# A change to a kernel

A Trainium2 kernel in raw Bass. Each change is traced through the code before it is run; then its result is given, and at the end why.

## The inputs

From the reference program:

~~~python
kernel_name = 'mk_vit_tower_cls_d2_tok_img4096_r4_eeacc0'
~~~

The reference program's inputs, by name, type and shape:

~~~text
x: float32 [32, 128, 64, 2]
cls_tok: float32 [1, 1, 1024]
L0_tok_log_dt: float32 [128, 2]
L0_tok_Lambda: float32 [64, 2]
L0_attn_Wqk_w: float32 [256, 1024]
L0_attn_Wqk_b: float32 [256]
L0_attn_Wv_w: float32 [128, 1024]
L0_attn_Wv_b: float32 [128]
L0_attn_Wo_w: float32 [1024, 128]
L0_attn_Wo_b: float32 [1024]
L0_ffn_W_org: float32 [1024, 1024]
L0_ffn_lora_down: float32 [8, 1024, 64]
L0_ffn_lora_up: float32 [8, 64, 1024]
L0_ffn_lora_keys: float32 [8, 128]
L0_ffn_Wq: float32 [128, 1024]
L1_attn_eta: float32 [1]
L1_ffn_gamma: float32 [1024]
L1_ffn_beta: float32 [1024]
L1_ffn_w1: float32 [1024, 1024]
L1_ffn_b1: float32 [1024]
L1_ffn_w3: float32 [1024, 1024]
L1_ffn_b3: float32 [1024]
~~~

## The kernel

This version passes the check below. Parts that the changes do not touch are left out, as marked.

~~~python
from contextlib import ExitStack
import math
import concourse.bass as bass
from concourse import mybir
F32 = mybir.dt.float32
BF16 = mybir.dt.bfloat16
I32 = mybir.dt.int32
F16 = mybir.dt.float16
ALU = mybir.AluOpType
ACT = mybir.ActivationFunctionType
X = mybir.AxisListType.X
P = 128
B, T, N, D = 32, 128, 64, 1024
KT = D // P
HEADS, HD = 8, 16
KEYS = T + 1
EXPERTS, RANK = 8, 64
RT = EXPERTS * RANK // P
LN_EPS = 1e-5
MAGIC = 12582912.0
QMAX = 127.0
CHUNKS, WIDTH = 4, 256
GROUP = 8
# ... lines 24 to 26 left out
X_SCALE, W_TOP, U_SCALE = 256.0, 32000.0, 2.0 ** -10
# ... lines 28 to 36 left out
        if name not in self.found:
            self.found[name] = self.nc.alloc_semaphore(f"{self.phase}_{name}")
        return self.found[name]
def after(eng, sem, count):
    if not isinstance(count, int) or count > 0:
        eng.wait_ge(sem, count)
def capped(count):
# ... lines 44 to 62 stand in the diff
        def sb(name, shape, dt=F32):
            return ctx.enter_context(nc.sbuf_tensor(name, shape, dt))
        def ps(name, shape):
            return ctx.enter_context(nc.psum_tensor(name, shape, F32))
        W = sb("tok_w", [P, T, B])
        Wswap = sb("tok_wswap", [P, T, B])
        A1 = sb("tok_a1", [P, T, CHUNKS])
# ... lines 70 to 74 left out
        with ExitStack() as sub:
            def tmp(name, shape, dt=F32):
                return sub.enter_context(nc.sbuf_tensor(name, shape, dt))
# ... lines 78 to 91 left out
            pt = [sub.enter_context(nc.psum_tensor(f"tok_pt{i}", [P, 4, T], F32)) for i in range(2)]
            sub_s = Sems(nc, sub, "toks")
            with nc.Block() as block:
# ... lines 95 to 115 left out
                def _(pe):
                    pe.wait_ge(sub_s["ident"], 2)
                    pe.wait_ge(sub_s["xn"], 64)
                    for j in range(16):
# ... lines 120 to 123 left out
                        src = (xn if j < 8 else xs)
# ... lines 125 to 153 left out
                    def go(ins):
                        count[0] += 1
                        ins.then_inc(sub_s["dve"], 1)
                        dve.wait_ge(sub_s["dve"], count[0])
# ... lines 158 to 246 left out
        stage = [sb(f"tok_st{i}", [P, GROUP, WIDTH]) for i in range(2)]
# ... lines 248 to 294 left out
                def exps(i, turn, odd):
                    act.wait_ge(s["arg"], i + 1)
                    act.activation(arg[odd][:], arg[odd][:], ACT.Exp).then_inc(s["exp"], 1)
# ... lines 298 to 317 left out
                def store(i, turn, odd):
                    sp.wait_ge(s["staged"], i + 1)
                    for a in range(CHUNKS):
                        sp.dma_start(x0_dram[:, bass.ds(i * GROUP, GROUP), a * WIDTH:(a + 1) * WIDTH],
                                     stage[odd][a * B:(a + 1) * B]).then_inc(s[f"stored{odd}"], 16)
# ... lines 323 to 325 left out
def transpose_tile(pe, out, src, ident, rows=P):
    for kt in range(KT):
        last = pe.transpose(out[:, kt, :rows], src[:, kt * P:(kt + 1) * P], ident[:rows, :rows])
    return last
def norm_stats(dve, s, tag, done, src, st, mv, ve, tick):
    rows = src.shape[0]
    dve.bn_stats(st[:rows, 0, :], src[:, 0:D // 2])
    dve.bn_stats(st[:rows, 1, :], src[:, D // 2:D]).then_inc(s[tag + "_bn"], 1)
    dve.wait_ge(s[tag + "_bn"], done + 1)
    finish_stats(dve, s, tag, done, st, mv, ve, tick, rows)
def finish_stats(dve, s, tag, done, st, mv, ve, tick, rows=P):
# ... lines 337 to 339 left out
    dve.tensor_scalar(ve[:rows, :], mv[:rows, 1:2], LN_EPS, None, ALU.add).then_inc(s[tag + "_ve"], 1)
class Chain:
    def __init__(self, eng, sem):
        self.eng, self.sem, self.count = eng, sem, 0
# ... lines 344 to 347 left out
def weight_phase(nc, w, ident, dram):
    with ExitStack() as ctx:
        s = Sems(nc, ctx, "wt")
        def sb(name, shape, dt=F32):
            return ctx.enter_context(nc.sbuf_tensor(name, shape, dt))
        flat = [sb(f"wt_flat{i}", [P, D]) for i in range(5)]
        small = sb("wt_keys", [EXPERTS, P])
# ... lines 355 to 357 left out
        sc = {m: sb(f"wt_sc{m}", [P, 1]) for m in ("w1", "w3")}
# ... lines 359 to 365 left out
        tiles = [(dram["wqk"].rearrange("(h c) d -> h c d", c=2)[:, 0, :], w["wq"]),
                 (dram["wqk"].rearrange("(h c) d -> h c d", c=2)[:, 1, :], w["wk"]),
                 (dram["wv"], w["wv"]), (dram["wrouter"], w["wrouter"]),
                 (dram["wo"].rearrange("(t p) h -> p t h", p=P), w["wo"])]
        with nc.Block() as block:
            @block.sync
            def _(sp):
                def load(i, turn, odd):
                    after(sp, s["org_t"], i - 1)
                    after(sp, s["w3_q"], i - 1)
                    rows = bass.ds(i * P, P)
                    for m in ("org", "w1", "w3"):
                        sp.dma_start(raw[m, odd][:], dram[m][rows, :]).then_inc(s[f"raw{odd}"], 16)
# ... lines 379 to 476 left out
def attend_phase(nc, w, ident, carried, dram):
    with ExitStack() as ctx:
        def sb(name, shape, dt=F32):
            return ctx.enter_context(nc.sbuf_tensor("at_" + name, shape, dt))
        def ps(name, shape):
            return ctx.enter_context(nc.psum_tensor("at_" + name, shape, F32))
        SC = HD ** 0.5 * HEADS ** 0.5
        bo = sb("bo", [P, D])
        bv = sb("bv", [P, HEADS, HD])
        bqk = sb("bqk", [P, 2])
        mask = sb("mask", [P, HEADS])
        mhalf = sb("mhalf", [P, 1])
        qc = sb("qc", [P, 1])
        kc = sb("kc", [P, 1])
        vc = sb("vc", [P, HEADS, HD + 1])
        qcbd = sb("qcbd", [P, HEADS])
        kcbd = sb("kcbd", [P, HEADS])
        vall = sb("vall", [P, B, HD + 1, HEADS])
        sct = sb("sct", [P, B, HEADS])
        mean = sb("mean", [P, KT, B])
        st, mv, tick = sb("st", [P, 2, 6]), sb("mv", [P, 2]), sb("tick", [P, 1])
        ve, rstd = sb("ve", [P, 1]), sb("rstd", [P, 1])
        st1, mv1 = sb("st1", [P, 2, 6]), sb("mv1", [P, 2])
        ve1, rstd1 = sb("ve1", [P, 1]), sb("rstd1", [P, 1])
        ones = sb("ones", [P, 1])
# ... lines 502 to 511 stand in the diff
        qkv = ps("qkv", [P, 4, P])
        scores = ps("scores", [P, HEADS, P])
        small = ps("small", [P, 512])
        y = ps("y", [P, D])
# ... lines 516 to 521 stand in the diff
                    sp.dma_start(clsb[:], dram["cls"].rearrange("a b d -> (a b d)").partition_broadcast(P)).then_inc(s["cls"], 16)
                    sp.dma_start(bqk[:], dram["bqk"].rearrange("(h c) -> h c", c=2)).then_inc(s["in"], 16)
# ... lines 524 to 529 stand in the diff
                    pool.memset(mask[:], 1.0).then_inc(s["mask"], 1)
                    pool.wait_ge(s["mask"], 2)
                    pool.affine_select(out=mask[:], in_=mask[:], compare_op=ALU.is_ge, fill=0.0, base=0,
                                       pattern=[[-HD, HEADS]], channel_multiplier=1).then_inc(s["mask"], 1)
                    pool.wait_ge(s["mask"], 3)
                    pool.affine_select(out=mask[:], in_=mask[:], compare_op=ALU.is_ge, fill=0.0, base=HD - 1,
                                       pattern=[[HD, HEADS]], channel_multiplier=-1).then_inc(s["mask"], 1)
                    pool.wait_ge(s["ln_ve"], 1)
                    pool.tensor_tensor(rstd[:], ve[:], mhalf[:], ALU.pow).then_inc(s["rstd"], 1)
                @block.vector
                def _(dve):
# ... lines 541 to 550 left out
                    dve.tensor_scalar(xl[:], clsb[:], mv[:, 0:1], rstd[:], ALU.subtract, ALU.mult).then_inc(s["xl"], 1)
# ... lines 552 to 564 left out
                    dve.wait_ge(s["in"], 48)
                    dve.wait_ge(s["mask"], 4)
                    dve.wait_ge(s["ones"], 1)
                    dve.tensor_scalar(qc[:], qkv[:, 0, 0:1], bqk[:, 0:1], None, ALU.add)
                    dve.tensor_scalar(kc[:], qkv[:, 1, 0:1], bqk[:, 1:2], None, ALU.add)
                    dve.tensor_tensor(vc[:, :, 0:HD], qkv[:, 2, :].rearrange("p (h e) -> p h e", h=HEADS), bv[:],
                                      ALU.add).then_inc(s["c"], 1)
# ... lines 572 to 577 stand in the diff
                    pe.transpose(small[0:1, 0:P], wtop[:], ident[:]).then_inc(s["wrow"], 1)
                    pe.wait_ge(s["xl"], 1)
                    transpose_tile(pe, big, xl, ident).then_inc(s["t"], 1)
                    pe.wait_ge(s["wvec"], 1)
                    pe.matmul(small[:, 256:258], ones_row[:], wvec[:], start=True, stop=True).then_inc(s["wspread"], 1)
                    pe.wait_ge(s["xT"], 1)
                    for j, (name, swap) in enumerate((("wq", False), ("wk", False), ("wv", True))):
# ... lines 585 to 589 left out
                def _(act):
                    act.wait_ge(s["t"], 1)
                    act.activation(xT[:], big[:], ACT.Copy).then_inc(s["xT"], 1)
                    act.wait_ge(s["wscale"], 1)
                    act.activation(wpair[:, 0], w["wqkv"][:], ACT.Copy, scale=wscale[:, 0:1]).then_inc(s["whi"], 1)
        with ExitStack() as sub:
# ... lines 596 to 769 stand in the diff
                        dve.tensor_tensor(o2[:], small[:, 0:HEADS * (HD + 1)].rearrange("p (h e) -> p h e", h=HEADS),
                                          o1[:], ALU.add).then_inc(s["o2"], 1)
                        dve.wait_ge(s["o2"], b + 1)
                        dve.reciprocal(rs[:], o2[:, :, HD]).then_inc(s["rs"], 1)
# ... lines 774 to 832 stand in the diff
            s = Sems(nc, sub, "am")
            HB = T // HEADS
            z = sb2("z", [P, 2, KEYS])
            zs, zr = sb2("zs", [P, 2]), sb2("zr", [P, 2])
            ztop = sb2("ztop", [P, 2])
            ztmp = sb2("ztmp", [P, 2, KEYS])
            pc = sb2("pc", [P, 2, P])
# ... lines 840 to 847 left out
            x1c, t32 = (w["head"][:B, i, :] for i in range(2))
            xlc = sb2("xlc", [B, D])
            xlcT = sb2("xlcT", [P, KT, B])
            meanT = sb2("meanT", [P, KT, B])
            qr = sb2("qr", [P, B])
            sel = sb2("sel", [EXPERTS, RT, P])
# ... lines 854 to 860 stand in the diff
            top1, rtop = sb2("top1", [1, 3]), sb2("rtop", [1, 3])
            vec = sb2("vec", [1, 4])
            both, gdi, onesr = sb2("both", [1, 2]), sb2("gdi", [1, 1]), sb2("onesr", [1, P])
            with nc.Block() as block:
                @block.gpsimd
                def _(pool):
# ... lines 867 to 874 left out
                        pool.tensor_tensor(rstd[:B], ve[:B], mhalf[:B], ALU.pow).then_inc(s["rstd"], 1)
# ... lines 876 to 885 left out
                def _(pe):
# ... lines 887 to 910 left out
                    for half in range(2):
                        cols = slice(half * 512, half * 512 + 512)
# ... lines 913 to 926 left out
                    def base(half):
                        cols = slice(half * 512, half * 512 + 512)
# ... lines 929 to 946 left out
                    for half in range(2):
                        cols = slice(half * 512, half * 512 + 512)
# ... lines 949 to 961 left out
                @block.scalar
                def _(act):
                    act.wait_ge(s["zc"], 1)
                    for t in range(2):
                        last = act.activation(z[:, t, :], ztmp[:, t, :], ACT.Exp, accum_out=zs[:, t:t + 1])
                    last.then_inc(s["ze"], 1)
# ... lines 968 to 974 stand in the diff
                @block.vector
                def _(dve):
                    go = Chain(dve, s["dve"])
                    def largest(n):
                        first, end = FFN_PARTS[n]
                        dve.tensor_reduce(top[:, n:n + 1], w["raw"][:, first:end, :].rearrange("p s d -> p (s d)"),
# ... lines 981 to 999 left out
                    dve.tensor_copy(pcc[:].rearrange("p t r -> p (t r)"), y[0:1, 0:2 * P]).then_inc(s["pc"], 1)
# ... lines 1001 to 1035 left out
                    dve.tensor_copy(tick[:], ones[:]).then_inc(s["top"], 1)
# ... lines 1037 to 1062 left out
                    dve.tensor_copy(carried["scale"][:], scores[:, 4, 0:4])
def split_phase(nc, w, ident, carried, xc_dram):
    with ExitStack() as ctx:
        s = Sems(nc, ctx, "sp")
        def sb(name, shape, dt=F32):
            return ctx.enter_context(nc.sbuf_tensor("sp_" + name, shape, dt))
        scale = carried["scale"]
# ... lines 1070 to 1097 left out
def last_phase(nc, w, ident, carried, dram):
    with ExitStack() as ctx:
        def sb(name, shape, dt=F32):
            return ctx.enter_context(nc.sbuf_tensor("tw_" + name, shape, dt))
        def ps(name, shape, dt=F32):
            return ctx.enter_context(nc.psum_tensor("tw_" + name, shape, dt))
        rows = {n: sb("row_" + n, [P, D]) for n in ("gamma", "beta", "b1", "b3")}
        eta = sb("eta", [P, 1])
        mhalf = sb("mhalf", [P, 1])
        x1 = [sb(f"x1_{i}", [P, D]) for i in range(2)]
# ... lines 1108 to 1111 left out
        xT = [w["spare"][:, 0, :].bitcast(F16).rearrange("p (s k) -> p s k", k=P), sb("xT", [P, 2 * KT, P], F16)[:]]
# ... lines 1113 to 1118 left out
        qT, q2T = sb("qT", [P, KT, P], BF16), sb("q2T", [P, KT, P], BF16)
        st, mv, tick = sb("st", [P, 2, 6]), sb("mv", [P, 2]), sb("tick", [P, 1])
        st3, mv3 = sb("st3", [P, 2, 6]), sb("mv3", [P, 2])
        (ve, rstd, rp1, nbm, v3, s3, am, sx, inv, am2, sx2, inv2, low, rsum, rinv, es, gc) = (
            sb(n, [P, 1]) for n in ("ve", "rstd", "rp1", "nbm", "v3", "s3", "am", "sx", "inv", "am2", "sx2",
                                    "inv2", "low", "rsum", "rinv", "es", "gc"))
# ... lines 1125 to 1131 left out
        sums, pcc = sb("sums", [1, B]), sb("pcc", [1, B])
# ... lines 1133 to 1139 left out
        pt, turns = gram[:, 0:P], ubank[:].rearrange("p a b -> p (a b)")
# ... lines 1141 to 1168 left out
                    def load(b, turn, odd):
                        after(sp, s["x2_1"], b - 1)
                        sp.dma_start(x1[odd][:], dram["x1"][b]).then_inc(s[f"x1_{odd}"], 16)
# ... lines 1172 to 1192 left out
                    def store(b, turn, odd):
                        sp.wait_ge(s["o"], b + 1)
                        sp.dma_start(dram["out"][b, 1:, :] if isinstance(b, int) else
                                     dram["out"][bass.ds(b, 1), 1:, :].rearrange("a t d -> (a t) d"),
                                     ob[:]).then_inc(s["stored"], 16)
# ... lines 1198 to 1214 left out
                        def stage(b, turn, odd):
                            after(pe, s[f"x2_{half}"], b)
                            cols = slice(half * 512, half * 512 + 512)
                            for kt in range(first, end):
                                hi, lo = (w["pair"][:, kt, k, cols] for k in range(2))
                                pe.matmul(y[:, cols], xT[odd][:, kt, :], hi, start=(kt == 0), stop=False)
                                pe.matmul(y[:, cols], xT[odd][:, kt, :], lo, start=False, stop=False)
                                pe.matmul(y[:, cols], xT[odd][:, KT + kt, :], hi, start=False, stop=False)
# ... lines 1223 to 1242 left out
                    def turn_p(b, turn, odd):
                        pe.wait_ge(s["prob"], b + 1)
                        pe.wait_ge(s["pc3"], b + 1)
                        pe.wait_ge(s["um"], capped(b + 2))
                        pe.transpose(pt, prob[:, 0:P], ident[:]).then_inc(s["pt"], 1)
                        pe.transpose(turns[0:3, 0:P], pc3[:], ident[:])
                        pe.transpose(turns[0:1, P:2 * P], gc[:], ident[:]).then_inc(s["rowt"], 1)
# ... lines 1250 to 1297 left out
                    def high(b, turn, odd):
                        act.wait_ge(s["xm"], b + 1)
                        after(act, s["readt"], b)
                        after(act, s["xmT"], 16 * b)
                        act.activation(xmh, xm[:], ACT.Copy).then_inc(s["xmh"], 1)
# ... lines 1303 to 1310 left out
                    def exps(b, turn, odd):
                        act.activation(warm[:, 1:2], warm[:, 2:3], ACT.Exp)
                        act.wait_ge(s["low"], b + 1)
                        after(act, s["es"], b)
                        act.activation(prob[:], gram[:, 0:KEYS], ACT.Exp, bias=low[:], scale=-X_SCALE ** -2,
                                       accum_out=rsum[:])\
                           .then_inc(s["prob"], 1)
# ... lines 1318 to 1321 left out
                    def p_out(b, turn, odd):
                        act.wait_ge(s["pt"], b + 1)
                        act.activation(pTh[:], pt, ACT.Copy, scale=P_SCALE).then_inc(s["pTh"], 1)
# ... lines 1325 to 1345 left out
                        pool.tensor_tensor(rstd[:], ve[:], mhalf[:], ALU.pow).then_inc(s["rstd"], 1)
# ... lines 1347 to 1453 left out
                            dve.scalar_tensor_tensor(x2[:, cols], y[:, cols], carried["scale"][:, 3:4], x1[odd][:, cols],
                                                     ALU.mult, ALU.add).then_inc(s[f"x2_{half}"], 1)
# ... lines 1456 to 1556 left out
def tower_program(nc, x, cls_tok, log_dt, lam, wqk, bqk, wv, bv, wo, bo, worg, down, up, keys, wq, eta,
# ... lines 1558 to 1562 left out
    with ExitStack() as ctx:
        def sb(name, shape, dt=F32):
            return ctx.enter_context(nc.sbuf_tensor(name, shape, dt))
        ident = sb("ident", [P, P])
# ... lines 1567 to 1611 left out
~~~

## The check

Each version is built for the chip and then run in the instruction-level simulator with its race detector on. The run must end, and the outputs must be finite and agree with the reference within bounds. A version can fail by a data race, a semaphore race, a deadlock, NaN or inf, wrong values, a read of memory that it has not written, or a refusal by the build. The simulator fills memory that was never written with NaN and refuses most reads of bytes that still belong to an earlier tile. The race detector takes semaphore waits and drains, with what follows from them, as order. Queue order serves between TensorE's matmuls and transposes, except in the row-tile case below; on another engine it does not order a compute instruction's write after an earlier compute instruction's read, whatever the distance. It also counts as data races, when nothing orders them, two engines on one PSUM bank and 32-partition quadrant, reads included; two matmuls from different row tiles of one tiling mode into one bank and quadrant; and two Pool instructions in which different Q7 cores both read or both write the same 16 partitions, the cores being counted from each operand's start partition. A wait on an engine's compute instruction covers its earlier compute instructions. Most reads of SBUF or PSUM bytes last written under another tensor's name are refused, padding included.

## Change 1, to the kernel above

~~~diff
--- before.py
+++ after.py
@@ -44,19 +44,19 @@
     return min(count, B) if isinstance(count, int) else count
 def spread(ap, axis, shape):
     return ap.unsqueeze(axis).to_broadcast(shape)
-def pipeline(eng, stages, head, tail, total=B):
+def pipeline(eng, stages, head, tail, total=B, unroll=2):
     offsets = [offset for _, offset in stages]
-    def step(turn, odd, static):
+    def step(turn, k, static):
         for stage, offset in stages:
-            if not static or 0 <= 2 * turn + odd + offset < total:
-                stage(2 * turn + odd + offset, turn + (odd + offset) // 2, (odd + offset) % 2)
+            if not static or 0 <= unroll * turn + k + offset < total:
+                stage(unroll * turn + k + offset, turn + (k + offset) // unroll, (k + offset) % unroll)
     for i in range(-max(offsets), head):
-        step(i // 2, i % 2, True)
-    with eng.Fori(head // 2, tail // 2) as turn:
-        step(turn, 0, False)
-        step(turn, 1, False)
+        step(i // unroll, i % unroll, True)
+    with eng.Fori(head // unroll, tail // unroll) as turn:
+        for k in range(unroll):
+            step(turn, k, False)
     for i in range(tail, total - min(offsets)):
-        step(i // 2, i % 2, True)
+        step(i // unroll, i % unroll, True)
 def token_phase(nc, x, log_dt, lam_in, x0_dram, ident):
     with ExitStack() as ctx:
         s = Sems(nc, ctx, "tok")
@@ -502,10 +502,11 @@
         xl = sb("xl", [P, D])
         xT = sb("xT", [P, KT, P])
         pair16 = xT[:].rearrange("p a b -> p (a b)").bitcast(F16).rearrange("p (k a b) -> p k a b", k=2, a=KT)
-        xTh, xTl = pair16[:, 0], pair16[:, 1]
+        eo, kus, kb = sb("eo", [P, 2]), sb("kus", [P, 2]), sb("kb", [P, 2])
+        bo3, ones3 = sb("bo3", [3, D], BF16), sb("ones3", [3, P], BF16)
         wpair = sb("wpair", [P, 2, 3, KT, P], F16)
         unscale = sb("unscale", [P, 1])
-        mone, nb1 = sb("mone", [P, 1]), sb("nb1", [P, 1])
+        mone = sb("mone", [P, 1])
         wtop, wm, wvec = sb("wtop", [P, 1]), sb("wm", [1, 1]), sb("wvec", [1, 2])
         ones_row, wscale = sb("ones_row", [1, P]), sb("wscale", [P, 2])
         big = ps("big", [P, KT, P])
@@ -516,6 +517,8 @@
         with ExitStack() as sub:
             s = Sems(nc, sub, "ac")
             clsb = sub.enter_context(nc.sbuf_tensor("at_clsb", [P, D], F32))
+            piece = sub.enter_context(nc.sbuf_tensor("at_piece", [1, 3, D], BF16))
+            rest = sub.enter_context(nc.sbuf_tensor("at_rest", [1, D], F32))
             with nc.Block() as block:
                 @block.sync
                 def _(sp):
@@ -524,6 +527,10 @@
                     sp.dma_start(bv[:].rearrange("p h e -> p (h e)"), dram["bv"].partition_broadcast(P)).then_inc(s["in"], 16)
                     sp.dma_start(bo[:], dram["bo"].partition_broadcast(P)).then_inc(s["in"], 16)
                     sp.wait_ge(s["in"], 48)
+                    sp.wait_ge(s["pieces"], 1)
+                    for k in range(3):
+                        sp.dma_start(bo3[k:k + 1, :], piece[:, k, :]).then_inc(s["bo3"], 16)
+                    sp.wait_ge(s["bo3"], 48)
                 @block.gpsimd
                 def _(pool):
                     pool.memset(mhalf[:], -0.5).then_inc(s["mask"], 1)
@@ -572,6 +579,15 @@
                     dve.wait_ge(s["c"], 1)
                     dve.tensor_scalar(qcbd[:], mask[:], qc[:], None, ALU.mult)
                     dve.tensor_scalar(kcbd[:], mask[:], kc[:], None, ALU.mult)
+                    dve.memset(ones3[:], 1.0)
+                    go(dve.tensor_reduce(eo[:], mask[:].rearrange("p (a b) -> p b a", b=2), X, ALU.add))
+                    dve.tensor_scalar(kus[:], eo[:], unscale[:], None, ALU.mult)
+                    dve.tensor_scalar(kb[:], eo[:], bqk[:, 1:2], None, ALU.mult)
+                    go(dve.tensor_copy(piece[:, 0, :], bo[0:1, :]))
+                    go(dve.tensor_tensor(rest[:], bo[0:1, :], piece[:, 0, :], ALU.subtract))
+                    go(dve.tensor_copy(piece[:, 1, :], rest[:]))
+                    go(dve.tensor_tensor(rest[:], rest[:], piece[:, 1, :], ALU.subtract))
+                    dve.tensor_copy(piece[:, 2, :], rest[:]).then_inc(s["pieces"], 1)
                 @block.tensor
                 def _(pe):
                     pe.wait_ge(s["wtop"], 1)
@@ -596,174 +612,214 @@
             def sb2(name, shape, dt=F32):
                 return sub.enter_context(nc.sbuf_tensor("at_" + name, shape, dt))
             s = Sems(nc, sub, "at")
-            x0, xb = ([w["down"][:, 4 * n + 2 * i:4 * n + 2 * i + 2, :].rearrange("p a b -> p (a b)") for i in range(2)]
-                      for n in range(2))
+            RING = 4
+            x0 = [w["down"][:, 2 * k:2 * k + 2, :].rearrange("p a b -> p (a b)") for k in range(RING)]
             x1 = [w["up"][:, i, :] for i in range(2)]
             xl1 = w["up"][:, 2, :]
-            kbd = w["up"][:, 3, :].rearrange("p (h k) -> p h k", h=HEADS)
+            xp = w["up"][:, 3, :].bitcast(F16)
+            xh, xlow = xp[:, 0:D], xp[:, D:2 * D]
+            xTh, xTl = pair16[:, 0], pair16[:, 1]
             p = [sb2(f"p_{i}", [P, HEADS, KEYS]) for i in range(2)]
-            qT, kT = sb2("qT", [P, P]), sb2("kT", [P, P])
-            top, top2 = sb2("top", [P, HEADS]), sb2("top2", [P, HEADS])
+            qT = sb2("qT", [P, P])
+            kEO = sb2("kEO", [P, 2, P])
+            top, top2, ntop = sb2("top", [P, HEADS]), sb2("top2", [P, HEADS]), sb2("ntop", [P, HEADS])
             pT = sb2("pT", [P, HEADS, P])
             o1, o2 = sb2("o1", [P, HEADS, HD + 1]), sb2("o2", [P, HEADS, HD + 1])
             rs, rstd8 = sb2("rs", [P, HEADS]), sb2("rstd8", [P, 1])
             rstd18 = sb2("rstd18", [P, 1])
             xl1h, xl1l = ([w["head"][:, i, :].bitcast(F16)[:, k * D:(k + 1) * D] for i in range(2)] for k in range(2))
             ones16 = sb2("ones16", [P, 1], F16)
-            nb0, xscale = sb2("nb0", [P, 1]), sb2("xscale", [P, 1])
+            nb0, nb1 = sb2("nb0", [P, 1]), sb2("nb1", [P, 1])
             ao, aoT = sb2("ao", [P, P]), sb2("aoT", [P, P])
+            def stats(dve, tag, done, src, st, mv, ve):
+                dve.bn_stats(st[:, 0, :], src[:, 0:D // 2])
+                dve.bn_stats(st[:, 1, :], src[:, D // 2:D]).then_inc(s[tag + "_bn"], 1)
+                dve.wait_ge(s[tag + "_bn"], done + 1)
+                dve.memset(tick[:], 0.0)
+                dve.bn_aggr(mv[:], st[:]).then_inc(s[tag + "_mv"], 1)
+                dve.wait_ge(s[tag + "_mv"], done + 1)
+                dve.tensor_scalar(ve[:], mv[:, 1:2], LN_EPS, X_SCALE ** -2, ALU.add, ALU.mult).then_inc(s[tag + "_ve"], 1)
             with nc.Block() as block:
                 @block.sync
                 def _(sp):
-                    def load(b, turn, odd):
-                        after(sp, s["xl"], b - 1)
-                        after(sp, s["xb"], b - 1)
-                        sp.dma_start(x0[odd][:], dram["x0"][b]).then_inc(s[f"x0_{odd}"], 16)
-                    def store(b, turn, odd):
+                    def load(b, turn, k):
+                        after(sp, s["x1"], b - 3)
+                        sp.dma_start(x0[k][:], dram["x0"][b]).then_inc(s[f"x0_{k}"], 16)
+                    def turn_h(b, turn, k):
+                        sp.wait_ge(s["ones16"], 1)
+                        sp.wait_ge(s["xh"], b + 1)
+                        sp.wait_ge(s["xT_free"], b + 1)
+                        sp.dma_start_transpose(xTh, xh).then_inc(s["xTh"], 16)
+                    def turn_l(b, turn, k):
+                        sp.wait_ge(s["ones16"], 1)
+                        sp.wait_ge(s["xlow"], b + 1)
+                        sp.dma_start_transpose(xTl, xlow).then_inc(s["xTl"], 16)
+                    def store(b, turn, k):
                         sp.wait_ge(s["x1"], b + 1)
-                        sp.dma_start(dram["x1"][b], x1[odd][:]).then_inc(s[f"stored{odd}"], 16)
-                    def store_pair(b, turn, odd):
+                        sp.dma_start(dram["x1"][b], x1[k % 2][:]).then_inc(s[f"stored{k % 2}"], 16)
+                    def store_pair(b, turn, k):
                         sp.wait_ge(s["xl1l"], b + 1)
-                        sp.dma_start(dram["xp"][b], w["head"][:, odd, :].bitcast(F16)).then_inc(s[f"paired{odd}"], 16)
-                    pipeline(sp, [(load, 2), (store_pair, -3), (store, -2)], 6, 28)
+                        sp.dma_start(dram["xp"][b], w["head"][:, k % 2, :].bitcast(F16)).then_inc(s[f"paired{k % 2}"], 16)
+                    pipeline(sp, [(store, -2), (load, 2), (turn_h, 1), (turn_l, 1), (store_pair, -2)], 8, 28, unroll=RING)
                     for odd in range(2):
                         sp.wait_ge(s[f"stored{odd}"], 16 * (B // 2))
                         sp.wait_ge(s[f"paired{odd}"], 16 * (B // 2))
                 @block.tensor
                 def _(pe):
-                    def turn_x(b, turn, odd):
-                        pe.wait_ge(s["xl"], b + 1)
-                        after(pe, s["pT"], b - 1)
-                        transpose_tile(pe, big, xl, ident).then_inc(s["t"], 1)
-                    def values(b, turn, odd):
+                    def project(b, turn, k):
+                        pe.wait_ge(s["xTh"], 16 * (b + 1))
+                        pe.wait_ge(s["xTl"], 16 * (b + 1))
+                        after(pe, s["kv"], b)
+                        after(pe, s["mean"], b - 3)
+                        for j, swap in enumerate((False, False, True)):
+                            for kt in range(KT):
+                                wh, wl = wpair[:, 0, j, kt, :], wpair[:, 1, j, kt, :]
+                                xhi, xlo = xTh[:, kt, :], xTl[:, kt, :]
+                                products = ((xhi, wh), (xhi, wl), (xlo, wh)) if swap else ((wh, xhi), (wh, xlo), (wl, xhi))
+                                for n, (l, r) in enumerate(products):
+                                    last = pe.matmul(qkv[:, j, :], l, r, start=(kt == 0 and n == 0),
+                                                     stop=(kt == KT - 1 and n == 2))
+                        last.then_inc(s["qkv"], 1)
+                    def turn_p(b, turn, k):
+                        pe.wait_ge(s["p"], b + 1)
+                        after(pe, s["pT"], b)
+                        for h in range(HEADS):
+                            last = pe.transpose(big[:, h, :], p[k % 2][:, h, 0:P], ident[:])
+                        last.then_inc(s["pt"], 1)
+                    def pairs(b, part):
+                        for parity in range(2):
+                            for g in (part, part + 2):
+                                rows = slice(32 * g, 32 * g + 32)
+                                last = pe.matmul(scores[:, 2 * g + parity, :], qT[rows, :], kEO[rows, parity, :],
+                                                 start=True, stop=True)
+                        last.then_inc(s[f"s{part}"], 1)
+                    def score0(b, turn, k):
+                        pe.wait_ge(s["kv"], b + 1)
+                        after(pe, s["p"], b)
+                        pairs(b, 0)
+                        pe.matmul(small[:, 256:256 + HEADS], qT[:], kcbd[:], start=True, stop=True)
+                        for parity in range(2):
+                            last = pe.matmul(small[:, 264:264 + HEADS], kEO[:, parity, :], qcbd[:], start=(parity == 0),
+                                             stop=(parity == 1))
+                        last.then_inc(s["sc"], 1)
+                    def score1(b, turn, k):
+                        pe.wait_ge(s["s0"], b + 1)
+                        pairs(b, 1)
+                    def values(b, turn, k):
                         pe.wait_ge(s["pT"], b + 1)
                         for h in range(HEADS):
                             last = pe.matmul(small[:, h * (HD + 1):(h + 1) * (HD + 1)], pT[:, h, :],
                                              vall[:, bass.ds(b, 1), :, h].rearrange("p a e -> p (a e)"),
                                              start=True, stop=True)
                         last.then_inc(s["pv"], 1)
-                    def project(b, turn, odd):
-                        pe.wait_ge(s["xT"], b + 1)
-                        after(pe, s["kv"], b)
-                        after(pe, s["mean"], b - 3)
-                        for j, swap in enumerate((False, False, True)):
-                            for kt in range(KT):
-                                wh, wl = wpair[:, 0, j, kt, :], wpair[:, 1, j, kt, :]
-                                xh, xlow = xTh[:, kt, :], xTl[:, kt, :]
-                                products = ((xh, wh), (xh, wl), (xlow, wh)) if swap else ((wh, xh), (wh, xlow), (wl, xh))
-                                for n, (l, r) in enumerate(products):
-                                    last = pe.matmul(qkv[:, j, :], l, r, start=(kt == 0 and n == 0),
-                                                     stop=(kt == KT - 1 and n == 2))
-                        last.then_inc(s["qkv"], 1)
-                    def turn_o(b, turn, odd):
-                        pe.wait_ge(s["ao"], b + 1)
-                        after(pe, s["mean"], b - 2)
-                        pe.transpose(qkv[:, 3, :], ao[:], ident[:]).then_inc(s["aot"], 1)
-                    def mean_x(b, turn, odd):
+                    def mean_x(b, turn, k):
                         pe.wait_ge(s["xl1l"], b + 1)
+                        pe.wait_ge(s["kv"], capped(b + 4))
                         after(pe, s["mean"], b)
-                        pe.wait_ge(s["aoT"], capped(b + 3))
                         for kt in range(KT):
                             cols = slice(kt * P, (kt + 1) * P)
-                            pe.matmul(qkv[:, 3, kt:kt + 1], xl1h[odd][:, cols], ones16[:], start=True, stop=False)
-                            last = pe.matmul(qkv[:, 3, kt:kt + 1], xl1l[odd][:, cols], ones16[:], start=False, stop=True)
+                            pe.matmul(qkv[:, 3, kt:kt + 1], xl1h[k % 2][:, cols], ones16[:], start=True, stop=False)
+                            last = pe.matmul(qkv[:, 3, kt:kt + 1], xl1l[k % 2][:, cols], ones16[:], start=False, stop=True)
                         last.then_inc(s["meant"], 1)
-                    def score(b, turn, odd):
-                        after(pe, s["sm1"], b)
-                        for half in range(2):
-                            pe.wait_ge(s[f"kbd{half}"], b + 1)
-                            heads = slice(half * 4, half * 4 + 4)
-                            pe.matmul(scores[:, heads, :], qT[:], kbd[:, heads, :], start=True, stop=True)\
-                              .then_inc(s[f"s{half}"], 1)
-                        after(pe, s["o2"], b)
-                        pe.matmul(small[:, 256:256 + HEADS], qT[:], kcbd[:], start=True, stop=True)
-                        last = pe.matmul(small[:, 264:264 + HEADS], kT[:], qcbd[:], start=True, stop=True)
-                        last.then_inc(s["sc"], 1)
-                    def out_project(b, turn, odd):
+                    def turn_o(b, turn, k):
+                        pe.wait_ge(s["ao"], b + 1)
+                        after(pe, s["x1"], b)
+                        pe.transpose(y[:, 0:P], ao[:], ident[:]).then_inc(s["aot"], 1)
+                    def out_project(b, turn, k):
                         pe.wait_ge(s["aoT"], b + 1)
-                        after(pe, s["x1"], b)
                         for half in range(2):
                             cols = slice(half * 512, half * 512 + 512)
-                            last = pe.matmul(y[:, cols], aoT[:], w["wo"][:, cols], start=True, stop=True)
+                            pe.matmul(y[:, cols], aoT[:], w["wo"][:, cols], start=True, stop=False)
+                            last = pe.matmul(y[:, cols], ones3[:], bo3[:, cols], start=False, stop=True)
                         last.then_inc(s["y"], 1)
-                    def turn_p(b, turn, odd):
-                        pe.wait_ge(s["xT"], capped(b + 2))
-                        for h in range(HEADS):
-                            if h % 4 == 0:
-                                pe.wait_ge(s[f"p{h // 4}"], b + 1)
-                            last = pe.transpose(big[:, h, :], p[odd][:, h, 0:P], ident[:])
-                        last.then_inc(s["pt"], 1)
                     pe.wait_ge(s["ones16"], 1)
-                    pipeline(pe, [(project, 0), (values, -1), (score, 0), (turn_o, -1), (turn_x, 1), (mean_x, -3),
-                                  (out_project, -1), (turn_p, 0)], 6, 28)
+                    pipeline(pe, [(project, 0), (turn_p, -1), (mean_x, -3), (score0, 0), (values, -1), (score1, 0), (turn_o, -1),
+                                  (out_project, -1)], 8, 28, unroll=RING)
                 @block.scalar
                 def _(act):
-                    def x_out(b, turn, odd):
-                        act.wait_ge(s["t"], b + 1)
-                        act.activation(xTh, big[:], ACT.Copy).then_inc(s["xTh"], 1)
-                    def norm_x(b, turn, odd):
+                    def norm_x(b, turn, k):
                         act.wait_ge(s["nb0"], b + 1)
-                        after(act, s["t"], b)
-                        act.activation(xl[:], x0[odd][:], ACT.Identity, bias=nb0[:], scale=rstd8[:]).then_inc(s["xl"], 1)
-                    def norm_1(b, turn, odd):
+                        after(act, s["xlow"], b)
+                        act.activation(xl[:], x0[k][:], ACT.Identity, bias=nb0[:], scale=rstd8[:]).then_inc(s["xl"], 1)
+                    def high(b, turn, k):
+                        act.wait_ge(s["xl"], b + 1)
+                        after(act, s["xTh"], 16 * b)
+                        act.activation(xh, xl[:], ACT.Copy).then_inc(s["xh"], 1)
+                    def p_out(b, turn, k):
+                        act.wait_ge(s["pt"], b + 1)
+                        after(act, s["pv"], b)
+                        act.activation(pT[:], big[:], ACT.Copy).then_inc(s["pT"], 1)
+                    def norm_1(b, turn, k):
                         act.wait_ge(s["nb1"], b + 1)
                         after(act, s["xl1l"], b)
-                        act.activation(xl1[:], x1[odd][:], ACT.Identity, bias=nb1[:], scale=rstd18[:]).then_inc(s["xl1"], 1)
-                    def high_1(b, turn, odd):
+                        act.activation(xl1[:], x1[k % 2][:], ACT.Identity, bias=nb1[:], scale=rstd18[:]).then_inc(s["xl1"], 1)
+                    def high_1(b, turn, k):
                         act.wait_ge(s["xl1"], b + 1)
                         after(act, s["meant"], b - 1)
-                        after(act, s[f"paired{odd}"], 16 * turn)
-                        act.activation(xl1h[odd], xl1[:], ACT.Copy).then_inc(s["xl1h"], 1)
-                    def o_out(b, turn, odd):
+                        after(act, s[f"paired{k % 2}"], 32 * turn + 16 * (k // 2))
+                        act.activation(xl1h[k % 2], xl1[:], ACT.Copy).then_inc(s["xl1h"], 1)
+                    def o_out(b, turn, k):
                         act.wait_ge(s["aot"], b + 1)
-                        act.activation(aoT[:], qkv[:, 3, :], ACT.Copy).then_inc(s["aoT"], 1)
-                    def exps(b, turn, odd):
-                        for half in range(2):
-                            act.wait_ge(s[f"sm{half}"], b + 1)
-                            heads = slice(half * 4, half * 4 + 4)
-                            act.activation(p[odd][:, heads, :], p[odd][:, heads, :], ACT.Exp).then_inc(s[f"p{half}"], 1)
-                    def p_out(b, turn, odd):
-                        act.wait_ge(s["pt"], b + 1)
-                        act.activation(pT[:], big[:], ACT.Copy).then_inc(s["pT"], 1)
-                    pipeline(act, [(norm_x, 1), (norm_1, -2), (high_1, -2), (o_out, -1), (x_out, 1), (exps, 0), (p_out, 0)], 6, 28)
+                        act.activation(aoT[:], y[:, 0:P], ACT.Copy).then_inc(s["aoT"], 1)
+                    def exps(b, turn, k):
+                        act.wait_ge(s["ntop"], b + 1)
+                        act.activation(p[k % 2][:, :, T], p[k % 2][:, :, T], ACT.Exp).then_inc(s["pc"], 1)
+                        for h in range(HEADS):
+                            last = act.activation(p[k % 2][:, h, 0:P], scores[:, h, :], ACT.Exp, bias=ntop[:, h:h + 1])
+                        last.then_inc(s["p"], 1)
+                    pipeline(act, [(norm_x, 1), (high, 1), (p_out, -1), (norm_1, -2), (high_1, -2), (o_out, -1), (exps, 0)],
+                             8, 28, unroll=RING)
                 @block.gpsimd
                 def _(pool):
-                    def pow0(b, turn, odd):
+                    def pow1(b, turn, k):
+                        pool.wait_ge(s["l1_ve"], b + 1)
+                        after(pool, s["xl1"], b)
+                        pool.tensor_tensor(rstd18[:], ve1[:], mhalf[:], ALU.pow).then_inc(s["rstd18"], 1)
+                        pool.wait_ge(s["rstd18"], b + 1)
+                        pool.tensor_tensor(nb1[:], mv1[:, 0:1], rstd18[:], ALU.mult).then_inc(s["nb1p"], 1)
+                        pool.wait_ge(s["nb1p"], b + 1)
+                        pool.tensor_tensor(nb1[:], nb1[:], mone[:], ALU.mult).then_inc(s["nb1"], 1)
+                    def low_1(b, turn, k):
+                        pool.wait_ge(s["xl1h"], b + 1)
+                        pool.tensor_tensor(xl1l[k % 2], xl1, xl1h[k % 2], ALU.subtract).then_inc(s["xl1l"], 1)
+                    def pow0(b, turn, k):
                         pool.wait_ge(s["ln_ve"], b + 1)
                         after(pool, s["xl"], b)
-                        pool.tensor_tensor(rstd[:], ve[:], mhalf[:], ALU.pow).then_inc(s["rstd"], 1)
-                        pool.wait_ge(s["rstd"], b + 1)
-                        pool.tensor_tensor(rstd8[:], rstd[:], xscale[:], ALU.mult).then_inc(s["rstd8"], 1)
+                        pool.tensor_tensor(rstd8[:], ve[:], mhalf[:], ALU.pow).then_inc(s["rstd8"], 1)
                         pool.wait_ge(s["rstd8"], b + 1)
                         pool.tensor_tensor(nb0[:], mv[:, 0:1], rstd8[:], ALU.mult).then_inc(s["nb0p"], 1)
                         pool.wait_ge(s["nb0p"], b + 1)
                         pool.tensor_tensor(nb0[:], nb0[:], mone[:], ALU.mult).then_inc(s["nb0"], 1)
-                    def pow1(b, turn, odd):
-                        pool.wait_ge(s["l1_ve"], b + 1)
-                        after(pool, s["xl1"], b)
-                        pool.tensor_tensor(rstd1[:], ve1[:], mhalf[:], ALU.pow).then_inc(s["rstd1"], 1)
-                        pool.wait_ge(s["rstd1"], b + 1)
-                        pool.tensor_tensor(rstd18[:], rstd1[:], xscale[:], ALU.mult).then_inc(s["rstd18"], 1)
-                        pool.wait_ge(s["rstd18"], b + 1)
-                        pool.tensor_tensor(nb1[:], mv1[:, 0:1], rstd18[:], ALU.mult).then_inc(s["nb1p"], 1)
-                        pool.wait_ge(s["nb1p"], b + 1)
-                        pool.tensor_tensor(nb1[:], nb1[:], mone[:], ALU.mult).then_inc(s["nb1"], 1)
-                    def low_1(b, turn, odd):
-                        pool.wait_ge(s["xl1h"], b + 1)
-                        pool.tensor_tensor(xl1l[odd], xl1, xl1h[odd], ALU.subtract).then_inc(s["xl1l"], 1)
-                    def bias(b, turn, odd):
-                        pool.wait_ge(s[f"x0_{odd}"], 16 * (turn + 1))
-                        after(pool, s["x1"], b - 1)
-                        pool.tensor_tensor(xb[odd][:], x0[odd][:], bo[:], ALU.add).then_inc(s["xb"], 1)
-                    pool.memset(xscale[:], X_SCALE).then_inc(s["xscale"], 1)
-                    pool.wait_ge(s["xscale"], 1)
-                    pipeline(pool, [(pow0, 1), (pow1, -2), (bias, 0), (low_1, -2)], 6, 28)
+                    pipeline(pool, [(pow1, -2), (low_1, -2), (pow0, 2)], 8, 28, unroll=RING)
                 @block.vector
                 def _(dve):
                     dve.memset(ones16[:], 1.0).then_inc(s["ones16"], 1)
-                    def norm_o(b, turn, odd):
-                        dve.wait_ge(s["p1"], b + 1)
-                        dve.tensor_tensor(o1[:], spread(p[odd][:, :, T], 2, [P, HEADS, HD + 1]), vc[:],
+                    dve.memset(tick[:], 0.0).then_inc(s["xT_free"], 1)
+                    def residual(b, turn, k):
+                        dve.wait_ge(s["y"], b + 1)
+                        after(dve, s[f"stored{k % 2}"], 32 * turn + 16 * (k // 2))
+                        dve.tensor_tensor(x1[k % 2][:], y[:], x0[k][:], ALU.add).then_inc(s["x1"], 1)
+                        dve.wait_ge(s["x1"], b + 1)
+                        after(dve, s["nb1"], b)
+                        stats(dve, "l1", b, x1[k % 2], st1, mv1, ve1)
+                    def keys(b, turn, k):
+                        dve.wait_ge(s["qkv"], b + 1)
+                        after(dve, s["s1"], b)
+                        dve.tensor_scalar(qT[:], qkv[:, 0, :], unscale[:], bqk[:, 0:1], ALU.mult, ALU.add)\
+                           .then_inc(s["xT_free"], 1)
+                        for parity in range(2):
+                            dve.tensor_scalar(kEO[:, parity, :], qkv[:, 1, :], kus[:, parity:parity + 1],
+                                              kb[:, parity:parity + 1], ALU.mult, ALU.add)
+                        dve.scalar_tensor_tensor(vall[:, bass.ds(b, 1), 0:HD, :].rearrange("p a e h -> p h (a e)"),
+                                                 qkv[:, 2, :].rearrange("p (h e) -> p h e", h=HEADS), unscale[:], bv[:],
+                                                 ALU.mult, ALU.add).then_inc(s["kv"], 1)
+                    def x_low(b, turn, k):
+                        dve.wait_ge(s["xh"], b + 1)
+                        after(dve, s["xTl"], 16 * b)
+                        dve.tensor_tensor(xlow, xl[:], xh, ALU.subtract).then_inc(s["xlow"], 1)
+                    def norm_o(b, turn, k):
+                        dve.wait_ge(s["pc"], b + 1)
+                        dve.tensor_tensor(o1[:], spread(p[k % 2][:, :, T], 2, [P, HEADS, HD + 1]), vc[:],
                                           ALU.mult).then_inc(s["o1"], 1)
                         dve.wait_ge(s["pv"], b + 1)
                         dve.wait_ge(s["o1"], b + 1)
@@ -774,59 +830,29 @@
                         dve.wait_ge(s["rs"], b + 1)
                         dve.scalar_tensor_tensor(ao[:].rearrange("p (h e) -> p h e", h=HEADS), o2[:, :, 0:HD], 1.0 / SC,
                                                  spread(rs[:], 2, [P, HEADS, HD]), ALU.mult, ALU.mult).then_inc(s["ao"], 1)
-                    def keys(b, turn, odd):
-                        dve.wait_ge(s["qkv"], b + 1)
-                        dve.tensor_scalar(kT[:], qkv[:, 1, :], unscale[:], bqk[:, 1:2], ALU.mult, ALU.add).then_inc(s["kT"], 1)
-                        dve.tensor_scalar(qT[:], qkv[:, 0, :], unscale[:], bqk[:, 0:1], ALU.mult, ALU.add)
-                        dve.wait_ge(s["kT"], b + 1)
-                        full = [P, HEADS // 2, P]
-                        for half in range(2):
-                            heads = slice(half * 4, half * 4 + 4)
-                            dve.tensor_tensor(kbd[:, heads, :], spread(kT[:], 1, full), spread(mask[:, heads], 2, full),
-                                              ALU.mult).then_inc(s[f"kbd{half}"], 1)
-                        dve.scalar_tensor_tensor(vall[:, bass.ds(b, 1), 0:HD, :].rearrange("p a e h -> p h (a e)"),
-                                                 qkv[:, 2, :].rearrange("p (h e) -> p h e", h=HEADS), unscale[:], bv[:],
-                                                 ALU.mult, ALU.add).then_inc(s["kv"], 1)
-                    def mean_out(b, turn, odd):
+                    def softmax(b, turn, k):
+                        dve.wait_ge(s["s1"], b + 1)
+                        dve.tensor_reduce(top[:, 0:4], scores[:, 0:4, :], X, ALU.max)
+                        dve.tensor_reduce(top[:, 4:8], scores[:, 4:8, :], X, ALU.max).then_inc(s["top"], 1)
+                        dve.wait_ge(s["sc"], b + 1)
+                        dve.tensor_scalar(sct[:, bass.ds(b, 1), :].rearrange("p a h -> p (a h)"),
+                                          small[:, 264:264 + HEADS], 1.0, None, ALU.mult)
+                        dve.wait_ge(s["top"], b + 1)
+                        dve.tensor_tensor(top2[:], small[:, 256:256 + HEADS], top[:], ALU.max).then_inc(s["top2"], 1)
+                        dve.wait_ge(s["top2"], b + 1)
+                        after(dve, s["p"], b)
+                        dve.tensor_tensor(p[k % 2][:, :, T], small[:, 256:256 + HEADS], top2[:], ALU.subtract).then_inc(s["spc"], 1)
+                        dve.tensor_scalar(ntop[:], top2[:], -1.0, None, ALU.mult).then_inc(s["ntop"], 1)
+                    def norm_a(b, turn, k):
+                        dve.wait_ge(s[f"x0_{k}"], 16 * (turn + 1))
+                        after(dve, s["nb0"], b)
+                        stats(dve, "ln", b, x0[k], st, mv, ve)
+                    def mean_out(b, turn, k):
                         dve.wait_ge(s["meant"], b + 1)
                         dve.tensor_scalar(mean[:, :, bass.ds(b, 1)], qkv[:, 3, 0:KT].unsqueeze(2), 1.0 / X_SCALE, None, ALU.mult)\
                            .then_inc(s["mean"], 1)
-                    def softmax(b, turn, odd):
-                        for half in range(2):
-                            dve.wait_ge(s[f"s{half}"], b + 1)
-                            heads = slice(half * 4, half * 4 + 4)
-                            last = dve.tensor_reduce(top[:, heads], scores[:, heads, :], X, ALU.max)
-                        last.then_inc(s["top"], 1)
-                        dve.wait_ge(s["top"], b + 1)
-                        dve.wait_ge(s["sc"], b + 1)
-                        dve.tensor_tensor(top2[:], small[:, 256:256 + HEADS], top[:], ALU.max).then_inc(s["top2"], 1)
-                        dve.tensor_scalar(sct[:, bass.ds(b, 1), :].rearrange("p a h -> p (a h)"),
-                                          small[:, 264:264 + HEADS], 1.0, None, ALU.mult)
-                        dve.wait_ge(s["top2"], b + 1)
-                        after(dve, s["pt"], b - 1)
-                        dve.tensor_tensor(p[odd][:, :, T], small[:, 256:256 + HEADS], top2[:], ALU.subtract)
-                        for half in range(2):
-                            heads = slice(half * 4, half * 4 + 4)
-                            dve.tensor_tensor(p[odd][:, heads, 0:P], scores[:, heads, :],
-                                              spread(top2[:, heads], 2, [P, HEADS // 2, P]), ALU.subtract)\
-                               .then_inc(s[f"sm{half}"], 1)
-                    def norm_a(b, turn, odd):
-                        dve.wait_ge(s[f"x0_{odd}"], 16 * (turn + 1))
-                        after(dve, s["nb0"], b)
-                        norm_stats(dve, s, "ln", b, x0[odd][:], st, mv, ve, tick)
-                    def residual(b, turn, odd):
-                        dve.wait_ge(s["y"], b + 1)
-                        dve.wait_ge(s["xb"], b + 1)
-                        after(dve, s[f"stored{odd}"], 16 * turn)
-                        dve.tensor_tensor(x1[odd][:], y[:], xb[odd][:], ALU.add).then_inc(s["x1"], 1)
-                        dve.wait_ge(s["x1"], b + 1)
-                        after(dve, s["nb1"], b)
-                        norm_stats(dve, s, "l1", b, x1[odd][:], st1, mv1, ve1, tick)
-                    def x_low(b, turn, odd):
-                        dve.wait_ge(s["xTh"], b + 1)
-                        dve.tensor_tensor(xTl, big[:], xTh, ALU.subtract).then_inc(s["xT"], 1)
-                    pipeline(dve, [(norm_a, 1), (residual, -2), (keys, 0), (norm_o, -1),
-                                   (softmax, 0), (x_low, 1), (mean_out, -3)], 6, 28)
+                    pipeline(dve, [(residual, -2), (keys, 0), (x_low, 1), (norm_o, -1), (softmax, 0), (norm_a, 2),
+                                   (mean_out, -3)], 8, 28, unroll=RING)
         with ExitStack() as sub:
             def sb2(name, shape, dt=F32):
                 return sub.enter_context(nc.sbuf_tensor("am_" + name, shape, dt))
@@ -854,7 +880,7 @@
             sr, er, nr = sb2("sr", [B, EXPERTS]), sb2("er", [B, EXPERTS]), sb2("nr", [B, 1])
             esum, einv = sb2("esum", [B, 1]), sb2("einv", [B, 1])
             cT = sb2("cT", [EXPERTS, B])
-            uc, ucrow = sb2("uc", [P, RT, B]), sb2("ucrow", [B, RT, P])
+            uc, ucrow = sb2("uc", [P, RT, B]), xl[:B, 0:RT * P].rearrange("b (j p) -> b j p", j=RT)
             mean2, g32 = sb2("m2", [B, 1]), sb2("g32", [B, 1])
             m8 = small
             top = sb2("top", [P, 3])
@@ -968,7 +994,7 @@
                     act.wait_ge(s["xlct"], 1)
                     act.activation(xlcT[:], big[:, :, 0:B], ACT.Copy).then_inc(s["xlcT"], 1)
                     act.wait_ge(s["ucr"], 1)
-                    act.activation(ucrow[:], scores[:B, 0:RT, :], ACT.Copy).then_inc(s["ucrow"], 1)
+                    act.activation(ucrow, scores[:B, 0:RT, :], ACT.Copy).then_inc(s["ucrow"], 1)
                     act.wait_ge(s["nr"], 1)
                     act.activation(er[:], sr[:], ACT.Exp, bias=nr[:], scale=128.0 ** -0.5, accum_out=esum[:])\
                        .then_inc(s["ee"], 1)
~~~

### Trace

**1. Hunks in order.**
- `pipeline` gains `unroll`. Stages receive `(b, turn, k)` with k = b mod unroll.
- Outer tensors of the attention phase: `eo`, `kus`, `kb`, `bo3`, `ones3` added. `nb1`, `xTh`, `xTl` move inwards.
- "ac" block: `piece`, `rest`, three DMAs into `bo3`, and a DVE tail.
- "at" block: `x0` becomes a ring of 4. `kbd`, `kT`, `xb`, `xscale` go. `xh`/`xlow` in `w["up"][:, 3]` are turned by DMA, `kEO` and `ntop` arrive, and all five engine programs are reordered.
- "am" block: `ucrow` becomes a view of `xl`.

**2. Pipeline arithmetic.** With unroll 4, head 8 and tail 28, the Fori runs turns 2..6 (i = 8..27). The static head starts at i = -2 for DVE, SP and Pool. There i//4 = -1, i%4 = 2, and offset 2 gives b = 0, turn 0, k 0. The tail ends at i = 34 for offset -3, b = 31. With unroll 2 the expressions equal the old ones.

**3. New bias path.** DVE waits `in` ≥ 48 before reading `bo`. `piece[0]`, `rest`, `piece[1]`, `rest`, `piece[2]` are each separated by `go`, which orders the in-place subtract. SP waits `pieces` ≥ 1, sends three DMAs and waits `bo3` ≥ 48. `go` and the write of `unscale` stand in left-out lines. Three bf16 pieces carry an fp32 value almost exactly. In `out_project` the K=128 matmul has `start=True`, and the K=3 one `start=False` adds on the same columns. No start falls between them in that bank. K=3 uses row tile 0 while the other uses the whole array, so they are not two row tiles of one mode.

**4. Even/odd keys.** `eo[p,0]` sums the mask over even heads: 1 if p's head is even. `kEO[:,par] = qkv*unscale*eo + bqk*eo`. Rows 32g..32g+31 hold heads 2g and 2g+1, so parity picks head 2g+parity. Output `scores[:, 2g+parity]` is right. The sum over both parities with `qcbd` equals the old `kT` product.

**5. Do row tiles meet in a bank?** `scores` is 4096 B: heads 0-3 in bank 0, 4-7 in bank 1. Part 0 uses g=0 (bank 0) and g=2 (bank 1). Part 1 uses g=1 and g=3. Within a part each bank sees one row tile. Between parts, `pe.wait_ge(s["s0"], b + 1)` stands. From part 1 to the next part 0, `after(pe, s["p"], b)` holds, since `p` follows `ntop`, which follows `s1`. Row starts 0/32/64/96 are the legal ones in the Trainium skill (TensorE: Matmul & The Clock Gate).

**6. Bank of `small`.** PE writes it in `score0(b)` and `values(b-1)`; DVE reads it in `norm_o` and `softmax`. `score0(b)` waits `kv` ≥ b+1. `keys(b)` follows `softmax(b-1)` and `norm_o(b-2)` on DVE, so both are covered. `softmax(b)` comes after `norm_o(b-1)`, which waited `pv` ≥ b, so `values(b-1)` is over.

**7. Bank of `qkv`.** `project(i)` waits `kv` ≥ i and `mean` ≥ i-3, covering `keys(i-1)` and `mean_out(i-4)`. `mean_x(i-3)` waits `kv` ≥ min(i+1, 32), so `keys(i)` has read. At i=10: `kv` ≥ 11, then `project(11)` waits `mean` ≥ 8, which is `mean_out(7)`. At i=34, `kv` ≥ 32 is met by 32 increments.

**8. Banks of `y` and `big`.** `turn_o(b)` writes `y[:, 0:P]` after `x1` ≥ b, so residual b-1 has read it. ACT copies it, and `out_project` waits `aoT`. `turn_p(b)` waits `pT` ≥ b before rewriting `big`.

**9. `xh`, `xlow`, `xTh`.** `high(b)` waits `xTh` ≥ 16b. `x_low(b)` waits `xTl` ≥ 16b. `norm_x(b)` waits `xlow` ≥ b, which also covers the earlier reads of `xl` and `xh`. `turn_h(b)` waits `xT_free` ≥ b+1: the memset gives 1, each `keys` adds 1 after `qkv`, so `project(b-1)` has finished reading. `turn_l` follows on the same queue behind that wait. Only one DMA per semaphore is in flight. Both transposes issue from SP on fp16 into SBUF with 128 rows. The page DMA: Bandwidth & Descriptors asks serialization only between different streams.

**10. Ring `x0`.** `load(b)` waits `x1` ≥ b-3, so residual b-4 is done, and through `y` so are its norm reads. Load 4 waits 1; load 3 needs none. `norm_a` waits `16*(turn+1)`, turn = b//4: for b=9, slot 1, 48, the third load.

**11. `x1` double buffer.** Stores of one parity before b number b//2 = 2·turn + k//2, matching `32 * turn + 16 * (k // 2)`. Does `residual(b)` overwrite what `norm_1(b-2)` reads? Its `nb1` wait comes after the write, so that does not help. However, `mean_out(b-2)` one step earlier waited `meant` ≥ b-1, which needs `xl1l`, `xl1h`, `xl1` of b-2. For b ≥ 2 this is always present.

**12. `p`, `ntop`, `ao`.** `exps` waits `ntop`, a later DVE instruction than the `spc` write. `softmax` rewrites `ntop` after `p` ≥ b. `turn_p(b)`'s read precedes `exps(b+2)` through `pv`. `norm_o(b)` overwrites `ao` after `residual(b-1)` saw `y` ≥ b, past `turn_o(b-1)`. `kEO` and `qT` wait `s1` ≥ b, which also covers the `sc` matmuls.

**13. Statistics.** `(var+eps)*X_SCALE^-2` to the power -0.5 is 256·rstd, replacing the `xscale` product. `mv` and `ve` are guarded by `after(dve, s["nb0"], b)`, `mv1` and `ve1` by `nb1`. Own waits order `st`, `mv` and `top2` rewrites on DVE.

**14. Cycle search at step i.** PE: `project` needs only step i-1 work. `mean_x` needs `keys(i)`, which needs `project(i)`. `values(i-1)` needs `p_out` after `norm_x`/`high(i+1)`, which need `xlow` ≥ i+1 and `xTh` ≥ 16(i+1), both step i-1. `turn_o` needs `norm_o`, which needs `values`. `out_project` needs ACT past `norm_1(i-2)`: `nb1` from `residual(i-2)`, DVE's first stage. SP's `store_pair(i-2)` is last. `pow0(i+2)` needs `norm_a(i+2)` and `xl` ≥ i+2. No cycle. At start: `load(0)`, `norm_a(0)`, `pow0(0)`, then `norm_x(0)`, `high(0)`, `x_low(0)`, turns.

**15. Space and `ucrow`.** Outer growth is 2048+256+24-4 B, against 2048 B saved in "am". The "ac" temporaries are 4096+6144+4096 = 14336 B, below "at" whose `p` 8256, `pT` 4096, `kEO` 1024, `qT`, `ao`, `aoT` 1536 and `o1`/`o2` 1088 already give 16000. The total cannot be formed. `ucrow` needs 512 floats of `xl`'s 1024 and is written by ACT before use. Other "am" uses of `xl` would stand in left-out lines.

**16. Weighing.** No fault appears. The riskiest access is the row-tiled score writes, closed by `pe.wait_ge(s["s0"], b + 1)`. Next is the `x1` overwrite, closed by `mean_out`'s `meant` wait. The remaining doubt is space in "am" and left-out users of `xl`. The forecast is that the version passes.

Verdict before the run: it passes the check (chance of passing: 82 in 100).

### Result

The version passed the check. It also gave the right result on a Trainium2 chip.

## Why change 1 passed

A near version failed with a data race:

~~~text
PsumBankConflict: PSUM bank conflict (core 0): PE WRITE(at_scores) and the earlier PE WRITE(at_scores) both use PSUM bank 3, partitions 0-31, and nothing orders them: the earlier instruction is PE instruction #538 and engine PE is only synchronized with PE instructions through #535. PSUM collision: two Tensor Engine matmuls from different row tiles (stationary operands at SBUF partitions 0 and 32, tiling mode 32x128) write the same PSUM bank quadrant (partitions 0-127 and 0-127) without ordering. The PE array runs different row tiles of one tiling mode concurrently; on trn2 this is NRT error 1004 (PSUM_COLLISION) at 4 or more fp32 columns per matmul and silently wrong sums at 1-2 columns.
[cut]
~~~

From that version to this one (the hunks that bear on the fault; 5 others are left out):

~~~diff
--- before.py
+++ after.py
@@ -687,21 +687,23 @@
                             last = pe.transpose(big[:, h, :], p[k % 2][:, h, 0:P], ident[:])
                         last.then_inc(s["pt"], 1)
-                    def score(b, turn, k):
+                    def pairs(b, part):
+                        for parity in range(2):
+                            for g in (part, part + 2):
+                                rows = slice(32 * g, 32 * g + 32)
+                                last = pe.matmul(scores[:, 2 * g + parity, :], qT[rows, :], kEO[rows, parity, :],
+                                                 start=True, stop=True)
+                        last.then_inc(s[f"s{part}"], 1)
+                    def score0(b, turn, k):
                         pe.wait_ge(s["kv"], b + 1)
                         after(pe, s["p"], b)
-                        for part in range(2):
-                            for parity in range(2):
-                                for g in (part, part + 2):
-                                    rows = slice(32 * g, 32 * g + 32)
-                                    last = pe.matmul(scores[:, 2 * g + parity, :], qT[rows, :], kEO[rows, parity, :],
-                                                     start=True, stop=True)
-                            if part == 0:
-                                pe.matmul(small[:, 256:256 + HEADS], qT[:], kcbd[:], start=True, stop=True)
-                            else:
-                                last.then_inc(s["s"], 1)
-                                for parity in range(2):
-                                    last = pe.matmul(small[:, 264:264 + HEADS], kEO[:, parity, :], qcbd[:], start=(parity == 0),
-                                                     stop=(parity == 1))
-                                last.then_inc(s["sc"], 1)
+                        pairs(b, 0)
+                        pe.matmul(small[:, 256:256 + HEADS], qT[:], kcbd[:], start=True, stop=True)
+                        for parity in range(2):
+                            last = pe.matmul(small[:, 264:264 + HEADS], kEO[:, parity, :], qcbd[:], start=(parity == 0),
+                                             stop=(parity == 1))
+                        last.then_inc(s["sc"], 1)
+                    def score1(b, turn, k):
+                        pe.wait_ge(s["s0"], b + 1)
+                        pairs(b, 1)
                     def values(b, turn, k):
                         pe.wait_ge(s["pT"], b + 1)
@@ -731,5 +734,5 @@
                         last.then_inc(s["y"], 1)
                     pe.wait_ge(s["ones16"], 1)
-                    pipeline(pe, [(project, 0), (turn_p, -1), (score, 0), (values, -1), (mean_x, -3), (turn_o, -1),
+                    pipeline(pe, [(project, 0), (turn_p, -1), (mean_x, -3), (score0, 0), (values, -1), (score1, 0), (turn_o, -1),
                                   (out_project, -1)], 8, 28, unroll=RING)
                 @block.scalar
~~~

The riskiest place is the score matmuls. Each contracts `rows = slice(32 * g, 32 * g + 32)`, so g picks the row tile, and `scores` spans two banks: heads 0 to 3 and heads 4 to 7. Part 0 sends g=0 to the first and g=2 to the second; part 1 sends g=1 and g=3 to those same banks.

The rule is in the message, the PSUM skill page and the check's terms: different row tiles of one tiling mode may not write one bank and quadrant without ordering, and queue order does not count.

The near version ran both parts inside `score`. Only a matmul into `small` stood between them, with no wait. Its message names `at_scores` and stationary operands at SBUF partitions 0 and 32, which are g=0 and g=1; the pair is likely head 0 or 1 against head 2 or 3.

This version ends part 0 with `last.then_inc(s[f"s{part}"], 1)`, and `score1` begins with `pe.wait_ge(s["s0"], b + 1)`. `values` is placed between them. Going back from part 1 to the next part 0, `after(pe, s["p"], b)` orders them: `p` follows `ntop`, which follows `s1`.

The trace in hindsight. The forecast was right. Step 5 decided it: it mapped g to row tile and head to bank, and closed both directions with `s0` and with `p`. The semaphore targets, the `stored` counts, the load of slot 1 at b=9 and the byte sums in step 15 recount as written. Step 5's bank numbers count from the start of `scores`; the message's bank 3 is the physical one. Step 3 left `go` and the write of `unscale` to left-out lines, and step 15 left the space total and other users of `xl` there; the pass settles these doubts for the check, and the correct chip result agrees.

To carry over. When a full-array matmul is split into 32-row tiles, map each tile's output to its PSUM bank, and require a wait or an explicit drain between any two different row tiles of one tiling mode that write one bank and quadrant, including across loop trips.
